# First full version of a hand-synchronised GRU plus ternary-weight gated FFN kernel: setup, weight preparation, recurrence and FFN over five engine programs

A Trainium2 kernel in raw Bass, reviewed for correctness before it was run.

## The reference

~~~python
import numpy as np
import jax
import jax.numpy as jnp
def _softmax(x, axis=-1):
    return jax.nn.softmax(x, axis=axis)
def _gelu(x):
    return jax.nn.gelu(x, approximate=True)
def _silu(x):
    return jax.nn.silu(x)
def _sigmoid(x):
    return jax.nn.sigmoid(x)
def _layernorm(x, axis=-1, eps=1e-05):
    m = jnp.mean(x, axis=axis, keepdims=True)
    v = jnp.var(x, axis=axis, keepdims=True)
    return (x - m) / jnp.sqrt(v + eps)
def _scatter_add(tgt, idx, src, axis=0):
    return tgt.at[idx].add(src)
def _segment_sum(src, seg, n):
    return jax.ops.segment_sum(src, seg, n)
kernel_name = 'mk_adaln_ffn_d1_seqx_r4_d76c18'
def setup_inputs(seed: int=0):
    np.random.seed(seed)
    _w = jnp.asarray
    def _rec_inputs():
        import jax
        import jax.numpy as jnp
        _rk = jax.random.key(seed)
        x = -1.394e-06 + 0.9999 * jax.random.normal(jax.random.fold_in(_rk, 1), (4, 512, 512), jnp.float32)
        _lenS = 512 - jax.random.randint(jax.random.fold_in(_rk, 7), (4,), 0, max(1, 512 // 4) + 1, jnp.int32)
        _lenS2 = 512 - jax.random.randint(jax.random.fold_in(_rk, 8), (4,), 0, max(1, 512 // 4) + 1, jnp.int32)
        cond_2048 = -0.00499425 + 1.0058 * jax.random.normal(jax.random.fold_in(_rk, 11), (4, 512), jnp.float32)
        return (x, cond_2048)
    x, cond_2048 = _rec_inputs()
    def _L0_cond_setup():
        import jax, jax.numpy as jnp
        import numpy as np
        B, T, D = (16, 128, 512)
        key = jax.random.key(seed)
        k0, k1, k2, k3 = jax.random.split(key, 4)
        scale = 1.0 / np.sqrt(D)
        return {'initial_state': jax.random.normal(k0, (B, D), jnp.float32), 'inputs': jax.random.normal(k1, (B, T, D), jnp.float32), 'W_ih': jax.random.normal(k2, (D, 3 * D), jnp.float32) * scale, 'W_hh': jax.random.normal(k3, (D, 3 * D), jnp.float32) * scale, 'b_ih': jnp.zeros((3 * D,), jnp.float32), 'b_hh': jnp.zeros((3 * D,), jnp.float32)}
    _L0_cond_all = _L0_cond_setup()
    _L0_cond_in = {k: v for k, v in _L0_cond_all.items() if k in ('W_ih', 'W_hh', 'b_ih', 'b_hh')}
    del _L0_cond_all
    def _L0_ffn_setup():
        import jax, jax.numpy as jnp
        import numpy as np
        EPS = 1e-08
        def _rmsnorm(x, g):
            return g * (x * jax.lax.rsqrt(jnp.mean(x * x, axis=-1, keepdims=True) + EPS))
        def _act_quant(x):
            scale = 127.0 / jnp.clip(jnp.max(jnp.abs(x), axis=-1, keepdims=True), 0.0001, None)
            y = jnp.clip(jnp.round(x * scale), -128, 127) / scale
            return x + jax.lax.stop_gradient(y - x)
        def _ternary_quant(w):
            s = jnp.mean(jnp.abs(w))
            wq = jnp.round(jnp.tanh(w / (s + EPS))) * jnp.arctanh(s)
            return w + jax.lax.stop_gradient(wq - w)
        def _linear_bit(x, w, g):
            xq = _act_quant(_rmsnorm(x, g))
            wq = _ternary_quant(w)
            return jnp.einsum('bsd,od->bso', xq, wq)
        key = jax.random.key(seed)
        k = jax.random.split(key, 4)
        B, S, D, H = (4, 512, 512, 2048)
        std_up = float(np.sqrt(2.0 / (D + H)))
        std_dn = float(np.sqrt(2.0 / (H + D)))
        return {'x': jax.random.normal(k[0], (B, S, D), dtype=jnp.float32), 'w1': jax.random.normal(k[1], (H, D), dtype=jnp.float32) * std_up, 'g1': jnp.ones((D,), dtype=jnp.float32), 'w2': jax.random.normal(k[2], (H, D), dtype=jnp.float32) * std_up, 'g2': jnp.ones((D,), dtype=jnp.float32), 'w3': jax.random.normal(k[3], (D, H), dtype=jnp.float32) * std_dn, 'g3': jnp.ones((H,), dtype=jnp.float32)}
    _L0_ffn_all = _L0_ffn_setup()
    _L0_ffn_in = {k: v for k, v in _L0_ffn_all.items() if k in ('w1', 'g1', 'w2', 'g2', 'w3', 'g3')}
    del _L0_ffn_all
    return {'x': x, 'cond_2048': cond_2048, 'L0_cond_W_ih': _L0_cond_in['W_ih'], 'L0_cond_W_hh': _L0_cond_in['W_hh'], 'L0_cond_b_ih': _L0_cond_in['b_ih'], 'L0_cond_b_hh': _L0_cond_in['b_hh'], 'L0_ffn_w1': _L0_ffn_in['w1'], 'L0_ffn_g1': _L0_ffn_in['g1'], 'L0_ffn_w2': _L0_ffn_in['w2'], 'L0_ffn_g2': _L0_ffn_in['g2'], 'L0_ffn_w3': _L0_ffn_in['w3'], 'L0_ffn_g3': _L0_ffn_in['g3']}
def reference(x, cond_2048, L0_cond_W_ih, L0_cond_W_hh, L0_cond_b_ih, L0_cond_b_hh, L0_ffn_w1, L0_ffn_g1, L0_ffn_w2, L0_ffn_g2, L0_ffn_w3, L0_ffn_g3):
    import jax
    import jax.numpy as jnp
    def _L0_cond_ref(initial_state, inputs, W_ih, W_hh, b_ih, b_hh):
        import jax, jax.numpy as jnp
        import numpy as np
        B, T, D = (16, 128, 512)
        def cell(h, x):
            gi = x @ W_ih + b_ih
            gh = h @ W_hh + b_hh
            i_r, i_z, i_n = jnp.split(gi, 3, axis=-1)
            h_r, h_z, h_n = jnp.split(gh, 3, axis=-1)
            r = jax.nn.sigmoid(i_r + h_r)
            z = jax.nn.sigmoid(i_z + h_z)
            n = jnp.tanh(i_n + r * h_n)
            h_new = (1.0 - z) * n + z * h
            return (h_new, h_new)
        xs = jnp.swapaxes(inputs, 0, 1)
        _, hs = jax.lax.scan(cell, initial_state, xs)
        return jnp.swapaxes(hs, 0, 1)
    def _L0_ffn_ref(x, w1, g1, w2, g2, w3, g3):
        import jax, jax.numpy as jnp
        import numpy as np
        EPS = 1e-08
        def _rmsnorm(x, g):
            return g * (x * jax.lax.rsqrt(jnp.mean(x * x, axis=-1, keepdims=True) + EPS))
        def _act_quant(x):
            scale = 127.0 / jnp.clip(jnp.max(jnp.abs(x), axis=-1, keepdims=True), 0.0001, None)
            y = jnp.clip(jnp.round(x * scale), -128, 127) / scale
            return x + jax.lax.stop_gradient(y - x)
        def _ternary_quant(w):
            s = jnp.mean(jnp.abs(w))
            wq = jnp.round(jnp.tanh(w / (s + EPS))) * jnp.arctanh(s)
            return w + jax.lax.stop_gradient(wq - w)
        def _linear_bit(x, w, g):
            xq = _act_quant(_rmsnorm(x, g))
            wq = _ternary_quant(w)
            return jnp.einsum('bsd,od->bso', xq, wq)
        swish = jax.nn.silu(_linear_bit(x, w1, g1))
        x_v = _linear_bit(x, w2, g2)
        h = swish * x_v
        return _linear_bit(h, w3, g3)
    x = x + _L0_ffn_ref(_L0_cond_ref(cond_2048, x, L0_cond_W_ih, L0_cond_W_hh, L0_cond_b_ih, L0_cond_b_hh), L0_ffn_w1, L0_ffn_g1, L0_ffn_w2, L0_ffn_g2, L0_ffn_w3, L0_ffn_g3)
    return x
_drawn_inputs = setup_inputs
def setup_inputs(seed=0):
    import zlib
    import numpy as np
    out = dict(_drawn_inputs(seed))
    spreads = {'L0_cond_b_ih': (0.0, 0.1),
     'L0_cond_b_hh': (0.0, 0.1),
     'L0_ffn_g1': (1.0, 0.2),
     'L0_ffn_g2': (1.0, 0.2),
     'L0_ffn_g3': (1.0, 0.2)}
    factors = {}
    for name, (base, spread) in spreads.items():
        noise = np.random.default_rng([zlib.crc32(name.encode()), seed]).standard_normal(out[name].shape)
        drawn = base * np.exp(spread * noise) if base else spread * noise
        out[name] = jnp.asarray(drawn.astype(out[name].dtype))
    for name, factor in factors.items():
        out[name] = (out[name] * factor).astype(out[name].dtype)
    return out
~~~

## The kernel

A first version; none has passed the check yet.

The kernel runs a 512-step GRU over four sequences and then a quantised gated FFN with a residual add, in 16 blocks of 32 steps (128 tokens). Recurrent weights and state are scaled by powers of two and split into fp16 high and low parts, so that near-fp32 products run on the fast matmul path. Input gates are injected into PSUM as three bf16 parts. FFN weights are ternarised once during setup (mean of absolute values, tanh, magic-number rounding), transposed and kept in SBUF. Dependencies are carried by explicit semaphores.

~~~python
from contextlib import ExitStack
import concourse.bass as bass
from concourse import mybir
F32 = mybir.dt.float32
F16 = mybir.dt.float16
BF16 = mybir.dt.bfloat16
I32 = mybir.dt.int32
ALU = mybir.AluOpType
ACT = mybir.ActivationFunctionType
AX = mybir.AxisListType
RED = bass.bass_isa.ReduceOp
P = 128
ROUND = 12582912.0
EXPONENT = 0x7F800000
def gru_ffn_program(nc, x, h0, w_ih, w_hh, b_ih, b_hh, w1, g1, w2, g2, w3, g3, out):
    B, T, D = x.shape
    H = w1.shape[0]
    KC = D // P
    HC = H // P
    TB = P // B
    NBLK = T // TB
    GB = 3 * KC * B
    OW = 512
    NOC = H // OW
    EPS = 1e-8
    ctx = ExitStack()
    with ctx:
        def sb(name, shape, dt):
            return ctx.enter_context(nc.sbuf_tensor(name, shape, dt))
        def sem(name):
            return ctx.enter_context(nc.semaphore(name))
        bank = [ctx.enter_context(nc.psum_tensor(f"bank{i}", [P, OW], F32)) for i in range(8)]
        ps_rz, ps_n = (bank[0], bank[2]), (bank[1], bank[3])
        ps_gi = (bank[4], bank[5])
        ps_up = (bank[5], bank[6])
        ps_tr = bank[7]
        whh_hi = sb("whh_hi", [P, KC, 3 * D], F16)
        whh_lo = sb("whh_lo", [P, KC, 3 * D], F16)
        wih = sb("wih", [P, KC, 3 * D], F32)
        wbig = sb("wbig", [P, HC * D], F32)
        hs = sb("hs", [P, KC, 2, B], F16)
        hist = sb("hist", [P, KC, TB, B], F32)
        pre = sb("pre", [P, 2, 4 * B], F32)
        gate = sb("gate", [P, 2, 4 * B], F32)
        msum = sb("msum", [P, 2, 2 * B], F32)
        cand = sb("cand", [P, 2, 2 * B], F32)
        omz = sb("omz", [P, 2, 2 * B], F32)
        zh = sb("zh", [P, 2, 2 * B], F32)
        tmix = sb("tmix", [P, 2, 2 * B], F32)
        inj = sb("inj", [P, TB, 2, 4, 3, B], BF16)
        bhn = sb("bhn", [P, 2, 2, 3, B], BF16)
        nbuf = sb("nbuf", [P, TB, KC, 4, B], F32)
        vst = sb("vst", [P, 8, P], F32)
        vres = sb("vres", [P, 8, P], F32)
        xT = sb("xT", [P, KC, P], F32)
        xb = sb("xb", [P, D], F32)
        identf = sb("identf", [P, P], F32)
        identb = sb("identb", [P, P], BF16)
        onesf = sb("onesf", [P, P], F32)
        sc = sb("sc", [P, 16], F32)
        rowm = sb("rowm", [P, KC + 2], F32)
        bias_in = sb("bias_in", [12, 2, P], F32)
        biasT = sb("biasT", [P, 2, 12], F32)
        bias = sb("bias", [P, 12], F32)
        bnv = sb("bnv", [P, 4], F32)
        bnr = sb("bnr", [P, 4, B], F32)
        h0_in = sb("h0_in", [B, D], F32)
        W_SCALE, H_SCALE, C, INV_C, NEG_H_SCALE, INV_H = (sc[:, i:i + 1] for i in range(6))
        W_MAX, H_MAX = sc[:, 6:7], sc[:, 7:8]
        g1r = sb("g1r", [P, D], F32)
        g2r = sb("g2r", [P, D], F32)
        g3r = sb("g3r", [P, H], F32)
        w1t = sb("w1t", [P, KC, H], BF16)
        w2t = sb("w2t", [P, KC, H], BF16)
        w3t = sb("w3t", [P, HC, D], BF16)
        wq = sb("wq", [P, 2, 8 * P], BF16)
        wth = sb("wth", [P, 2, 8 * P], F32)
        asum = sb("asum", [P, 3, HC], F32)
        asum1 = sb("asum1", [P, 3], F32)
        at = sb("at", [P, 12, 3], F32)
        htok = sb("htok", [P, D], F32)
        scr = sb("scr", [P, OW], F32)
        xn = sb("xn", [P, D], F32)
        xq = sb("xq", [P, 2, D], BF16)
        xqT = sb("xqT", [P, 2 * KC, P], BF16)
        st = sb("st", [P, 24], F32)
        ssq = sb("ssq", [P, NOC], F32)
        sg = sb("sg", [P, 2, OW], F32)
        sa = sb("sa", [P, 2, OW], F32)
        u = sb("u", [P, OW], F32)
        hh = wbig[:, 0:H]
        hq = wbig[:, H:H + H // 2].bitcast(BF16)
        hqT = wbig[:, 2 * H:2 * H + H // 2].bitcast(BF16).rearrange("p (k n) -> p k n", k=HC)
        ot = sb("ot", [P, D], F32)
        powe = sb("powe", [P, 1], F32)
        (whh_in, wih_in, bias_ld, h0_ld, g_ld, raw_in, x_in, out_done) = (
            sem(n) for n in ("whh_in", "wih_in", "bias_ld", "h0_ld", "g_ld", "raw_in", "x_in", "out_done"))
        (const_done, wmax_done, scales_done, tr_setup, setup_act, abs_done, mean_ps, mean_sb, ln_done, atanh_done,
         tanh_w, wq_done, wtr_ps, wtr_sb, split_done, raw_free) = (
            sem(n) for n in ("const_done", "wmax_done", "scales_done", "tr_setup", "setup_act", "abs_done", "mean_ps",
                             "mean_sb", "ln_done", "atanh_done", "tanh_w", "wq_done", "wtr_ps", "wtr_sb",
                             "split_done", "raw_free"))
        (rz_done, n_done, pre_done, nmul_done, gate_done, m_done, cand_done, upd_done, t_done, h_hi_done, h_done,
         h_lo_done) = (
            sem(n) for n in ("rz_done", "n_done", "pre_done", "nmul_done", "gate_done", "m_done", "cand_done",
                             "upd_done", "t_done", "h_hi_done", "h_done", "h_lo_done"))
        (xT_ps, xT_sb, gi_ps, gi_sb, inj_done, inj_chain) = (
            sem(n) for n in ("xT_ps", "xT_sb", "gi_ps", "gi_sb", "inj_done", "inj_chain"))
        (tok_ps, tok_sb, ss_done, rs_chain, q_chain, xq_done, xqT_ps, xqT_sb, up_ps, act_up, hh_done, ss3_done,
         hq_done, hqT_ps, hqT_sb, down_ps, o_done, mix_done) = (
            sem(n) for n in ("tok_ps", "tok_sb", "ss_done", "rs_chain", "q_chain", "xq_done", "xqT_ps", "xqT_sb",
                             "up_ps", "act_up", "hh_done", "ss3_done", "hq_done", "hqT_ps", "hqT_sb", "down_ps",
                             "o_done", "mix_done"))
        dve_chain = sem("dve_chain")
        silu_done = sem("silu_done")
        raw = wbig[:, :]
        whh_raw = raw[:, 0:KC * 3 * D].rearrange("p (k n) -> p k n", k=KC)
        def wcols(w, k, g, c):
            return w[:, k, g * D + c * P:g * D + (c + 1) * P]
        FFN_W = ((w1, w1t), (w2, w2t), (w3, w3t))
        block = ctx.enter_context(nc.Block())
        @block.sync
        def _(sp):
            for k in range(KC):
                sp.dma_start(whh_raw[:, k, :], w_hh[k * P:(k + 1) * P, :]).then_inc(whh_in, 16)
            sp.dma_start(bias_in[:, 0, :], b_ih.rearrange("(a p) -> a p", p=P)).then_inc(bias_ld, 16)
            sp.dma_start(bias_in[:, 1, :], b_hh.rearrange("(a p) -> a p", p=P)).then_inc(bias_ld, 16)
            sp.dma_start(h0_in[:, :], h0).then_inc(h0_ld, 16)
            sp.dma_start(wih[:, :, :], w_ih.rearrange("(k p) n -> p k n", p=P)).then_inc(wih_in, 16)
            sp.dma_start(g1r[:, :], g1.partition_broadcast(P)).then_inc(g_ld, 16)
            sp.dma_start(g2r[:, :], g2.partition_broadcast(P)).then_inc(g_ld, 16)
            sp.dma_start(g3r[:, :], g3.partition_broadcast(P)).then_inc(g_ld, 16)
            for i, (w, _) in enumerate(FFN_W):
                if i == 0:
                    sp.wait_ge(split_done, 1)
                else:
                    sp.wait_ge(raw_free, 8 * i)
                rows = w.shape[0] // P
                sp.dma_start(raw.rearrange("p (r n) -> p r n", r=rows),
                             w.rearrange("(r p) n -> p r n", p=P)).then_inc(raw_in, 16)
            with sp.Fori(0, NBLK) as b:
                sp.wait_ge(o_done, b)
                sp.dma_start(xb[:, :], x[:, bass.ds(b * TB, TB), :].rearrange("b t d -> t b d")).then_inc(x_in, 16)
                sp.wait_ge(o_done, b + 1)
                sp.dma_start(out[:, bass.ds(b * TB, TB), :].rearrange("b t d -> t b d"), ot[:, :]).then_inc(out_done, 16)
            sp.wait_ge(out_done, 16 * NBLK)
        @block.gpsimd
        def _(pool):
            pool.memset(identf[:, :], 0.0).then_inc(const_done, 1)
            pool.memset(onesf[:, :], 1.0).then_inc(const_done, 1)
            pool.memset(powe[:, :], -0.5).then_inc(const_done, 1)
            pool.wait_ge(const_done, 3)
            pool.affine_select(out=identf[:, :], in_=identf[:, :], compare_op=ALU.not_equal, fill=1.0, base=0,
                               pattern=[[-1, P]], channel_multiplier=1).then_inc(const_done, 1)
            pool.wait_ge(const_done, 4)
            pool.tensor_copy(identb[:, :], identf[:, :]).then_inc(const_done, 1)
            pool.wait_ge(wmax_done, 1)
            pool.partition_all_reduce(W_MAX, rowm[:, KC:KC + 1], P, RED.max).then_inc(const_done, 1)
            pool.wait_ge(wmax_done, 2)
            pool.partition_all_reduce(H_MAX, rowm[:, KC + 1:KC + 2], P, RED.max).then_inc(const_done, 1)
            with pool.Fori(0, NBLK) as b:
                pool.wait_ge(gi_sb, 12 * b + 8)
                pool.wait_ge(n_done, 2 * TB * b)
                v4 = vst[:, :, :].rearrange("p g (t b) -> p t g b", b=B)
                r4 = vres[:, :, :].rearrange("p g (t b) -> p t g b", b=B)
                parts = inj[:, :, :, :, :, :].rearrange("p t h g s b -> p t (h g) s b")
                pool.tensor_copy(parts[:, :, :, 0, :], v4).then_inc(inj_chain, 1)
                pool.wait_ge(inj_chain, 3 * b + 1)
                pool.tensor_tensor(r4, v4, parts[:, :, :, 0, :], ALU.subtract).then_inc(inj_chain, 1)
                pool.wait_ge(inj_chain, 3 * b + 2)
                pool.tensor_copy(parts[:, :, :, 1, :], r4).then_inc(inj_chain, 1)
                pool.wait_ge(inj_chain, 3 * b + 3)
                pool.tensor_tensor(parts[:, :, :, 2, :], r4, parts[:, :, :, 1, :], ALU.subtract).then_inc(inj_done, 1)
                pool.wait_ge(ss_done, 2 * b + 1)
                pool.tensor_scalar(st[:, 1:2], st[:, 0:1], 1.0 / D, EPS, ALU.mult, ALU.add).then_inc(rs_chain, 1)
                pool.wait_ge(rs_chain, 4 * b + 1)
                pool.tensor_tensor(st[:, 2:3], st[:, 1:2], powe[:, :], ALU.pow).then_inc(rs_chain, 1)
                pool.wait_ge(ss_done, 2 * b + 2)
                pool.tensor_scalar(st[:, 4:5], st[:, 3:4], 1.0 / H, EPS, ALU.mult, ALU.add).then_inc(rs_chain, 1)
                pool.wait_ge(rs_chain, 4 * b + 3)
                pool.tensor_tensor(st[:, 5:6], st[:, 4:5], powe[:, :], ALU.pow).then_inc(rs_chain, 1)
        @block.tensor
        def _(pe):
            pe.wait_ge(const_done, 5)
            pe.wait_ge(bias_ld, 32)
            pe.wait_ge(h0_ld, 16)
            for i in range(2):
                pe.transpose(ps_tr[:, 12 * i:12 * i + 12], bias_in[:, i, :], identf[0:12, 0:12])
            for c in range(KC):
                last = pe.transpose(ps_tr[:, 32 + B * c:32 + B * c + B], h0_in[:, c * P:(c + 1) * P], identf[0:B, 0:B])
            last.then_inc(tr_setup, 1)
            n = 0
            for i, (w, _) in enumerate(FFN_W):
                pe.wait_ge(abs_done, i + 1)
                pe.matmul(ps_gi[0][:, i:i + 1], onesf[:, :], asum1[:, i:i + 1], start=True, stop=True)\
                    .then_inc(mean_ps, 1)
                for j in range(8):
                    pe.wait_ge(wq_done, n + 1)
                    if n >= 1:
                        pe.wait_ge(wtr_sb, n)
                    for m in range(8):
                        last = pe.transpose(ps_tr[:, :].bitcast(BF16)[:, m * P:(m + 1) * P],
                                            wq[:, n % 2, m * P:(m + 1) * P], identb[:, :])
                    last.then_inc(wtr_ps, 1)
                    n += 1
            pe.wait_ge(wtr_sb, 24)
            pe.wait_ge(wih_in, 16)
            pe.wait_ge(split_done, 1)
            def half_products(half, kk, wait_lo):
                for gates, ps, done in (((0, 1), ps_rz[half], rz_done), ((2,), ps_n[half], n_done)):
                    for lo in (1, 0):
                        if wait_lo is not None and not lo and gates[0] == 0:
                            pe.wait_ge(h_lo_done, wait_lo)
                        for g in gates:
                            for cc in range(2):
                                for k in kk:
                                    c = 2 * half + cc
                                    at_ = ((g % 2) * 2 + cc if g < 2 else cc) * 3 * B
                                    if lo:
                                        last = pe.matmul(ps[:, at_:at_ + B], wcols(whh_lo, k, g, c), hs[:, k, 0, :],
                                                         start=False, stop=False, skip_group_check=True)
                                    else:
                                        last = pe.matmul(ps[:, at_:at_ + 2 * B], wcols(whh_hi, k, g, c), hs[:, k, :, :],
                                                         start=False, stop=False, skip_group_check=True)
                    if kk[0] == 2:
                        last.then_inc(done, 1)
            def inject(b, s, half):
                t = b * (2 * TB) + 2 * s + half
                pe.wait_ge(pre_done, t + 1)
                pe.wait_ge(nmul_done, t + 1)
                pe.matmul(ps_rz[half][:, 0:12 * B], identb[:, :], inj[:, s, half, :, :, :], start=True, stop=False,
                          skip_group_check=True)
                pe.matmul(ps_n[half][:, 0:6 * B], identb[:, :], bhn[:, half, :, :, :], start=True, stop=False,
                          skip_group_check=True)
            with pe.Fori(0, NBLK) as b:
                pe.wait_ge(x_in, 16 * b + 16)
                pe.wait_ge(o_done, b)
                for c in range(KC):
                    last = pe.transpose(ps_tr[:, c * P:(c + 1) * P], xb[:, c * P:(c + 1) * P], identf[:, :])
                last.then_inc(xT_ps, 1)
                pe.wait_ge(xT_sb, b + 1)
                for q in range(3):
                    if q == 2:
                        pe.wait_ge(gi_sb, 12 * b + 4)
                    for j in range(4):
                        for k in range(KC):
                            last = pe.matmul(ps_gi[q % 2][:, j * P:(j + 1) * P],
                                             wih[:, k, q * D + j * P:q * D + (j + 1) * P], xT[:, k, :],
                                             start=(k == 0), stop=(k == KC - 1), skip_group_check=True)
                    last.then_inc(gi_ps, 1)
                pe.wait_ge(inj_done, b + 1)
                for s in range(TB):
                    t = b * (2 * TB) + 2 * s
                    inject(b, s, 0)
                    pe.wait_ge(h_hi_done, t + 1)
                    half_products(0, (0, 1), t + 1)
                    inject(b, s, 1)
                    half_products(1, (0, 1), None)
                    pe.wait_ge(h_hi_done, t + 2)
                    half_products(0, (2, 3), t + 2)
                    half_products(1, (2, 3), None)
                pe.wait_ge(h_done, 2 * TB * (b + 1))
                for c in range(KC):
                    last = pe.transpose(ps_tr[:, c * P:(c + 1) * P], hist[:, c, :, :], identf[:, :])
                last.then_inc(tok_ps, 1)
                pe.wait_ge(xq_done, 2 * b + 2)
                pe.wait_ge(tok_sb, b + 1)
                for j in range(2):
                    for c in range(KC):
                        last = pe.transpose(ps_tr[:, :].bitcast(BF16)[:, (KC * j + c) * P:(KC * j + c + 1) * P],
                                            xq[:, j, c * P:(c + 1) * P], identb[:, :])
                last.then_inc(xqT_ps, 1)
                pe.wait_ge(xqT_sb, b + 1)
                for oc in range(NOC):
                    if oc >= 1:
                        pe.wait_ge(hh_done, NOC * b + oc)
                    for j, wt in enumerate((w1t, w2t)):
                        for k in range(KC):
                            last = pe.matmul(ps_up[j][:, :], xqT[:, KC * j + k, :], wt[:, k, oc * OW:(oc + 1) * OW],
                                             start=(k == 0), stop=(k == KC - 1))
                        last.then_inc(up_ps, 1)
                pe.wait_ge(hq_done, b + 1)
                for m in range(HC):
                    last = pe.transpose(ps_up[m // 8][:, :].bitcast(BF16)[:, (m % 8) * P:(m % 8 + 1) * P],
                                        hq[:, m * P:(m + 1) * P], identb[:, :])
                last.then_inc(hqT_ps, 1)
                pe.wait_ge(hqT_sb, 2 * b + 2)
                for m in range(HC):
                    last = pe.matmul(ps_tr[:, :], hqT[:, m, :], w3t[:, m, :], start=(m == 0), stop=(m == HC - 1))
                last.then_inc(down_ps, 1)
        @block.scalar
        def _(act):
            act.wait_ge(scales_done, 1)
            for k in range(KC):
                act.activation(whh_hi[:, k, :], whh_raw[:, k, :], ACT.Identity, scale=W_SCALE).then_inc(setup_act, 1)
            act.wait_ge(abs_done, 4)
            act.activation(at[:, 4, :], at[:, 3, :], ACT.Ln).then_inc(ln_done, 1)
            act.wait_ge(ln_done, 1)
            act.activation(at[:, 5, :], at[:, 4, :], ACT.Tanh, scale=0.5).then_inc(ln_done, 1)
            n = 0
            for i, (w, wt) in enumerate(FFN_W):
                for j in range(8):
                    act.wait_ge(mean_sb, i + 1)
                    if n >= 2:
                        act.wait_ge(wq_done, n - 1)
                    act.activation(wth[:, n % 2, :], raw[:, j * 8 * P:(j + 1) * 8 * P], ACT.Tanh,
                                   scale=at[:, 1, i:i + 1]).then_inc(raw_free, 1)
                    act.wait_ge(wtr_ps, n + 1)
                    if i < 2:
                        for r in range(2):
                            last = act.copy(wt[:, :, (2 * j + r) * P:(2 * j + r + 1) * P],
                                            ps_tr[:, :].bitcast(BF16)[:, r * D:(r + 1) * D].rearrange("p (k n) -> p k n", k=KC))
                    else:
                        last = act.copy(wt[:, 8 * (j % 2):8 * (j % 2) + 8, (j // 2) * P:(j // 2 + 1) * P],
                                        ps_tr[:, :].bitcast(BF16).rearrange("p (k n) -> p k n", k=8))
                    last.then_inc(wtr_sb, 1)
                    n += 1
            with act.Fori(0, NBLK) as b:
                act.wait_ge(xT_ps, b + 1)
                act.copy(xT[:, :, :], ps_tr[:, :].rearrange("p (k n) -> p k n", k=KC)).then_inc(xT_sb, 1)
                act.wait_ge(inj_chain, 3 * b)
                act.wait_ge(inj_done, b)
                act.wait_ge(scales_done, 5)
                for q in range(3):
                    for j in range(KC):
                        if j == 0:
                            act.wait_ge(gi_ps, 3 * b + q + 1)
                        if q < 2:
                            dst = vst[:, (j // 2) * 4 + q * 2 + j % 2, :]
                        else:
                            dst = nbuf[:, :, j, 3, :]
                        act.activation(dst, ps_gi[q % 2][:, j * P:(j + 1) * P], ACT.Identity,
                                       bias=bias[:, 4 * q + j:4 * q + j + 1], scale=C).then_inc(gi_sb, 1)
                for s in range(TB):
                    for half in range(2):
                        t = b * (2 * TB) + 2 * s + half
                        act.wait_ge(pre_done, t + 3)
                        act.activation(gate[:, half, :], pre[:, half, :], ACT.Sigmoid, scale=INV_C).then_inc(gate_done, 1)
                        act.wait_ge(m_done, t + 1)
                        act.activation(cand[:, half, :], msum[:, half, :], ACT.Tanh, scale=INV_C).then_inc(cand_done, 1)
                act.wait_ge(tok_ps, b + 1)
                act.activation(htok[:, :], ps_tr[:, :], ACT.Identity, scale=INV_H).then_inc(tok_sb, 1)
                act.wait_ge(tok_sb, b + 1)
                act.activation(scr[:, :], htok[:, :], ACT.Square, accum_out=st[:, 0:1]).then_inc(ss_done, 1)
                act.wait_ge(xqT_ps, b + 1)
                act.copy(xqT[:, :, :], ps_tr[:, :].bitcast(BF16).rearrange("p (k n) -> p k n", k=8)).then_inc(xqT_sb, 1)
                for oc in range(NOC):
                    act.wait_ge(up_ps, 2 * NOC * b + 2 * oc + 1)
                    act.wait_ge(mix_done, 2 * b + 2)
                    if oc >= 2:
                        act.wait_ge(hh_done, NOC * b + oc - 1)
                    act.activation(sg[:, oc % 2, :], ps_up[0][:, :], ACT.Sigmoid, scale=st[:, 16:17]).then_inc(act_up, 1)
                    act.activation(sa[:, oc % 2, :], ps_up[0][:, :], ACT.Identity, scale=st[:, 16:17]).then_inc(act_up, 1)
                    act.wait_ge(hh_done, NOC * b + oc + 1)
                    act.activation(scr[:, :], hh[:, oc * OW:(oc + 1) * OW], ACT.Square,
                                   accum_out=ssq[:, oc:oc + 1]).then_inc(ss3_done, 1)
                act.wait_ge(hqT_ps, b + 1)
                for i in range(2):
                    act.copy(hqT[:, 8 * i:8 * i + 8, :],
                             ps_up[i][:, :].bitcast(BF16).rearrange("p (k n) -> p k n", k=8)).then_inc(hqT_sb, 1)
        @block.vector
        def _(dve):
            count = [0]
            def link(ins):
                count[0] += 1
                ins.then_inc(dve_chain, 1)
                dve.wait_ge(dve_chain, count[0])
            for k in range(KC):
                dve.wait_ge(whh_in, 16 * k + 16)
                ins = dve.tensor_reduce(rowm[:, k:k + 1], whh_raw[:, k, :], AX.X, ALU.max, apply_absolute_value=True)
            link(ins)
            dve.tensor_reduce(rowm[:, KC:KC + 1], rowm[:, 0:KC], AX.X, ALU.max).then_inc(wmax_done, 1)
            link(dve.memset(rowm[:, KC + 1:KC + 2], 1.0))
            dve.wait_ge(h0_ld, 16)
            link(dve.tensor_reduce(sc[0:B, 8:9], h0_in[:, :], AX.X, ALU.max, apply_absolute_value=True))
            dve.tensor_scalar(rowm[0:B, KC + 1:KC + 2], sc[0:B, 8:9], 1.0, None, ALU.max).then_inc(wmax_done, 1)
            dve.wait_ge(const_done, 7)
            link(dve.tensor_scalar(sc[:, 9:10], W_MAX, 1e-20, None, ALU.max))
            link(dve.tensor_copy(sc[:, 10:11], H_MAX))
            ib = sc[:, 9:11].bitcast(I32)
            link(dve.tensor_scalar(ib, ib, EXPONENT, None, ALU.bitwise_and))
            link(dve.tensor_scalar(sc[:, 0:2].bitcast(I32), ib, -1.0, float((254 + 12) << 23), ALU.mult, ALU.add))
            dve.tensor_scalar(NEG_H_SCALE, H_SCALE, -1.0, None, ALU.mult).then_inc(scales_done, 1)
            link(dve.tensor_tensor(C, W_SCALE, H_SCALE, ALU.mult))
            link(dve.tensor_scalar(INV_C.bitcast(I32), C.bitcast(I32), -1.0, float(254 << 23), ALU.mult, ALU.add))
            dve.tensor_scalar(INV_H.bitcast(I32), H_SCALE.bitcast(I32), -1.0, float(254 << 23), ALU.mult, ALU.add)\
                .then_inc(scales_done, 1)
            dve.wait_ge(tr_setup, 1)
            link(dve.tensor_copy(biasT[:, :, :], ps_tr[:, 0:24].rearrange("p (a n) -> p a n", a=2)))
            link(dve.tensor_copy(bias[:, 8:12], biasT[:, 0, 8:12]))
            link(dve.tensor_tensor(bias[:, 0:8], biasT[:, 0, 0:8], biasT[:, 1, 0:8], ALU.add))
            dve.tensor_scalar(bias[:, :], bias[:, :], C, None, ALU.mult).then_inc(scales_done, 1)
            link(dve.tensor_scalar(bnv[:, :], biasT[:, 1, 8:12], C, None, ALU.mult))
            bn4 = bnv[:, :].unsqueeze(2).broadcast_to([P, KC, B])
            bh = bhn[:, :, :, :, :].rearrange("p h c s b -> p (h c) s b")
            link(dve.tensor_copy(bh[:, :, 0, :], bn4))
            link(dve.tensor_tensor(bnr[:, :, :], bn4, bh[:, :, 0, :], ALU.subtract))
            link(dve.tensor_copy(bh[:, :, 1, :], bnr[:, :, :]))
            dve.tensor_tensor(bh[:, :, 2, :], bnr[:, :, :], bh[:, :, 1, :], ALU.subtract).then_inc(scales_done, 1)
            h_first = hist[:, :, TB - 1, :]
            link(dve.tensor_scalar(h_first, ps_tr[:, 32:32 + KC * B].rearrange("p (c b) -> p c b", c=KC), H_SCALE, None,
                                   ALU.mult))
            link(dve.tensor_copy(hs[:, :, 0, :], h_first))
            dve.tensor_tensor(hs[:, :, 1, :], h_first, hs[:, :, 0, :], ALU.subtract).then_inc(scales_done, 1)
            dve.wait_ge(scales_done, 5)
            dve.memset(st[:, 20:21], 0.0).then_inc(pre_done, 2)
            dve.memset(st[:, 20:21], 0.0).then_inc(nmul_done, 2)
            dve.memset(st[:, 20:21], 0.0).then_inc(h_hi_done, 2)
            dve.memset(st[:, 20:21], 0.0).then_inc(h_lo_done, 2)
            for k in range(KC):
                dve.wait_ge(setup_act, k + 1)
                ins = dve.scalar_tensor_tensor(out=whh_lo[:, k, :], in0=whh_raw[:, k, :], scalar=W_SCALE,
                                               in1=whh_hi[:, k, :], op0=ALU.mult, op1=ALU.subtract)
            ins.then_inc(split_done, 1)
            n = 0
            for i, (w, wt) in enumerate(FFN_W):
                dve.wait_ge(raw_in, 16 * i + 16)
                link(dve.tensor_reduce(asum[:, i, :], raw.rearrange("p (r n) -> p r n", r=HC), AX.X, ALU.add,
                                       apply_absolute_value=True))
                dve.tensor_reduce(asum1[:, i:i + 1], asum[:, i, :], AX.X, ALU.add).then_inc(abs_done, 1)
                dve.wait_ge(mean_ps, i + 1)
                link(dve.tensor_scalar(at[:, 0, i:i + 1], ps_gi[0][:, i:i + 1], 1.0 / (H * D), None, ALU.mult))
                link(dve.tensor_scalar(at[:, 2, i:i + 1], at[:, 0, i:i + 1], EPS, None, ALU.add))
                dve.reciprocal(at[:, 1, i:i + 1], at[:, 2, i:i + 1]).then_inc(mean_sb, 1)
                for j in range(8):
                    dve.wait_ge(raw_free, n + 1)
                    if n >= 2:
                        dve.wait_ge(wtr_ps, n - 1)
                    dve.tensor_scalar(wq[:, n % 2, :], wth[:, n % 2, :], ROUND, -ROUND, ALU.add, ALU.add)\
                        .then_inc(wq_done, 1)
                    n += 1
            link(dve.tensor_scalar(at[:, 6, :], at[:, 0, :], -1.0, 1.0, ALU.mult, ALU.add))
            link(dve.reciprocal(at[:, 7, :], at[:, 6, :]))
            link(dve.tensor_scalar(at[:, 8, :], at[:, 0, :], 1.0, None, ALU.add))
            dve.tensor_tensor(at[:, 3, :], at[:, 8, :], at[:, 7, :], ALU.mult).then_inc(abs_done, 1)
            dve.wait_ge(ln_done, 2)
            link(dve.tensor_tensor(at[:, 6, :], at[:, 5, :], at[:, 5, :], ALU.mult))
            link(dve.tensor_scalar(at[:, 7, :], at[:, 6, :], -1.0, 1.0, ALU.mult, ALU.add))
            link(dve.reciprocal(at[:, 8, :], at[:, 7, :]))
            link(dve.tensor_tensor(at[:, 9, :], at[:, 0, :], at[:, 5, :], ALU.subtract))
            link(dve.tensor_tensor(at[:, 10, :], at[:, 9, :], at[:, 8, :], ALU.mult))
            link(dve.scalar_tensor_tensor(out=at[:, 11, :], in0=at[:, 4, :], scalar=0.5, in1=at[:, 10, :],
                                          op0=ALU.mult, op1=ALU.add))
            dve.wait_ge(g_ld, 48)
            ATANH = at[:, 11, :]
            def halves(s, half, t):
                nb = nbuf[:, s, 2 * half:2 * half + 2, :, :]
                r = gate[:, half, 0:2 * B].rearrange("p (c b) -> p c b", c=2).unsqueeze(2).broadcast_to([P, 2, 3, B])
                dve.wait_ge(n_done, t + 1)
                dve.wait_ge(gate_done, t + 1)
                dve.tensor_tensor(nb[:, :, 0:3, :], ps_n[half][:, 0:6 * B].rearrange("p (c s b) -> p c s b", c=2, s=3), r,
                                  ALU.mult).then_inc(nmul_done, 1)
                dve.wait_ge(nmul_done, t + 3)
                dve.tensor_reduce(msum[:, half, :].rearrange("p (c b) -> p c b", c=2), nb.rearrange("p c s b -> p c b s"),
                                  AX.X, ALU.add).then_inc(m_done, 1)
            def gates_sum(half, t):
                dve.wait_ge(rz_done, t + 1)
                dve.tensor_reduce(pre[:, half, :].rearrange("p (g b) -> p g b", b=B),
                                  ps_rz[half][:, 0:12 * B].rearrange("p (g s b) -> p g b s", g=4, s=3), AX.X,
                                  ALU.add).then_inc(pre_done, 1)
            def mix(s, half):
                z = gate[:, half, 2 * B:4 * B]
                dve.tensor_scalar(omz[:, half, :], z, NEG_H_SCALE, H_SCALE, ALU.mult, ALU.add).then_inc(upd_done, 1)
                dve.tensor_tensor(zh[:, half, :].rearrange("p (c b) -> p c b", c=2), z.rearrange("p (c b) -> p c b", c=2),
                                  hist[:, 2 * half:2 * half + 2, (s - 1) % TB, :],
                                  ALU.mult).then_inc(upd_done, 1)
            def update(s, half, t):
                hi = hs[:, 2 * half:2 * half + 2, 0, :]
                lo = hs[:, 2 * half:2 * half + 2, 1, :]
                zv = zh[:, half, :].rearrange("p (c b) -> p c b", c=2)
                tv = tmix[:, half, :].rearrange("p (c b) -> p c b", c=2)
                hv = hist[:, 2 * half:2 * half + 2, s, :]
                dve.wait_ge(cand_done, t + 1)
                dve.wait_ge(upd_done, 2 * t + 2)
                dve.tensor_tensor(tmix[:, half, :], omz[:, half, :], cand[:, half, :], ALU.mult).then_inc(t_done, 1)
                dve.wait_ge(t_done, t + 1)
                dve.tensor_tensor(hi, tv, zv, ALU.add).then_inc(h_hi_done, 1)
                dve.tensor_tensor(hv, tv, zv, ALU.add).then_inc(h_done, 1)
                dve.wait_ge(h_done, t + 1)
                dve.wait_ge(h_hi_done, t + 3)
                dve.tensor_tensor(lo, hv, hi, ALU.subtract).then_inc(h_lo_done, 1)
            with dve.Fori(0, NBLK) as b:
                dve.wait_ge(gi_sb, 12 * b + 12)
                for s in range(TB):
                    t = b * (2 * TB) + 2 * s
                    gates_sum(0, t)
                    halves(s, 0, t)
                    mix(s, 0)
                    gates_sum(1, t + 1)
                    update(s, 0, t)
                    halves(s, 1, t + 1)
                    mix(s, 1)
                    update(s, 1, t + 1)
                links = [0]
                NL = 16
                def step(ins):
                    links[0] += 1
                    ins.then_inc(q_chain, 1)
                    dve.wait_ge(q_chain, NL * b + links[0])
                def quant(src, rs, g, col):
                    step(dve.scalar_tensor_tensor(out=src[1], in0=src[0], scalar=rs, in1=g, op0=ALU.mult, op1=ALU.mult))
                    step(dve.tensor_reduce(st[:, col:col + 1], src[1], AX.X, ALU.max, apply_absolute_value=True))
                    step(dve.tensor_scalar(st[:, col + 1:col + 2], st[:, col:col + 1], 1e-4, 1.0 / 127.0, ALU.max, ALU.mult))
                    step(dve.reciprocal(st[:, col + 2:col + 3], st[:, col + 1:col + 2]))
                dve.wait_ge(rs_chain, 4 * b + 2)
                dve.wait_ge(tok_sb, b + 1)
                for j, g in enumerate((g1r, g2r)):
                    quant((htok[:, :], xn[:, :]), st[:, 2:3], g[:, :], 6 + 4 * j)
                    step(dve.tensor_scalar(xn[:, :], xn[:, :], st[:, 8 + 4 * j:9 + 4 * j], ROUND, ALU.mult, ALU.add))
                    dve.tensor_scalar(xq[:, j, :], xn[:, :], -ROUND, 127.0, ALU.add, ALU.min).then_inc(xq_done, 1)
                    dve.tensor_tensor(st[:, 16 + j:17 + j], st[:, 7 + 4 * j:8 + 4 * j], ATANH[:, j:j + 1],
                                      ALU.mult).then_inc(mix_done, 1)
                for oc in range(NOC):
                    dve.wait_ge(act_up, 2 * NOC * b + 2 * oc + 2)
                    dve.tensor_tensor(u[:, :], sg[:, oc % 2, :], sa[:, oc % 2, :], ALU.mult).then_inc(silu_done, 1)
                    dve.wait_ge(silu_done, NOC * b + oc + 1)
                    dve.wait_ge(up_ps, 2 * NOC * b + 2 * oc + 2)
                    dve.scalar_tensor_tensor(out=hh[:, oc * OW:(oc + 1) * OW], in0=ps_up[1][:, :], scalar=st[:, 17:18],
                                             in1=u[:, :], op0=ALU.mult, op1=ALU.mult).then_inc(hh_done, 1)
                dve.wait_ge(ss3_done, NOC * b + NOC)
                dve.tensor_reduce(st[:, 3:4], ssq[:, :], AX.X, ALU.add).then_inc(ss_done, 1)
                dve.wait_ge(rs_chain, 4 * b + 4)
                quant((hh[:, :], hh[:, :]), st[:, 5:6], g3r[:, :], 18)
                step(dve.tensor_scalar(hh[:, :], hh[:, :], st[:, 20:21], ROUND, ALU.mult, ALU.add))
                dve.tensor_scalar(hq[:, :], hh[:, :], -ROUND, 127.0, ALU.add, ALU.min).then_inc(hq_done, 1)
                step(dve.tensor_tensor(st[:, 22:23], st[:, 19:20], ATANH[:, 2:3], ALU.mult))
                assert links[0] == NL, links
                dve.wait_ge(down_ps, b + 1)
                dve.wait_ge(out_done, 16 * b)
                dve.wait_ge(x_in, 16 * b + 16)
                dve.scalar_tensor_tensor(out=ot[:, :], in0=ps_tr[:, :], scalar=st[:, 22:23], in1=xb[:, :], op0=ALU.mult,
                                         op1=ALU.add).then_inc(o_done, 1)
_INS = ['x', 'cond_2048', 'L0_cond_W_ih', 'L0_cond_W_hh', 'L0_cond_b_ih', 'L0_cond_b_hh', 'L0_ffn_w1', 'L0_ffn_g1',
        'L0_ffn_w2', 'L0_ffn_g2', 'L0_ffn_w3', 'L0_ffn_g3']
def kernel(**inputs):
    import numpy as _np
    import concourse.bacc as _bacc
    from concourse import mybir as _mybir
    from concourse.bass_utils import run_bass_kernel_spmd as _run
    nc = _bacc.Bacc("TRN2", target_bir_lowering=False, num_devices=1)
    arrays, args = {}, []
    for name in _INS:
        a = _np.ascontiguousarray(inputs[name])
        arrays[f"in_{name}_dram"] = a
        args.append(nc.dram_tensor(f"in_{name}_dram", a.shape, _mybir.dt.from_np(a.dtype), kind="ExternalInput").ap())
    shape = arrays["in_x_dram"].shape
    args.append(nc.dram_tensor("out_0_dram", shape, _mybir.dt.float32, kind="ExternalOutput").ap())
    gru_ffn_program(nc, *args)
    r = _run(nc, [arrays], core_ids=[0])
    return r.results[0]["out_0_dram"]
~~~

## The check

The check is the build for the chip, then a run in the instruction-level simulator with its race detector on. The run must end, and the outputs must be finite and agree with the reference within bounds. The ways it can end:

A. it passes
B. a data race: two accesses to the same memory (SBUF, PSUM or DRAM) that nothing orders, a PSUM bank conflict among them
C. a semaphore race: a wait that different increments can meet, or an increment or clear that is not ordered with a wait and can change what the wait sees
D. deadlock or hang: instructions wait on each other for ever, whether the build finds the cycle, the simulator stops, or the run times out
E. NaN or inf turns up in an output or on the way
F. wrong values: finite, but they differ from the reference by more than the check allows
G. a read of memory that was never written or still holds another tile's data, or an access out of bounds
H. the build refuses the kernel: no space, an operand or instruction that the hardware rules do not allow, or a check of the builder such as low-precision accumulation
I. the chip stops the program with an error

## The review, before the run

**Setup order across ScalarE and VectorE (least trusted).** After the four `whh_hi` activations, ScalarE executes `act.wait_ge(abs_done, 4)`, then Ln and Tanh for the arctanh. Only after that does it enter its `for i, (w, wt) in enumerate(FFN_W)` loop.

All increments of `abs_done` are on VectorE. There is one per weight, after `asum1`, which makes three. The fourth is on `at[:, 3, :]`, which stands after VectorE's whole weight loop.

Inside that loop, at i=0 and j=0, VectorE executes `dve.wait_ge(raw_free, n + 1)`, which needs `raw_free` ≥ 1. The only increment of `raw_free` is on ScalarE's `wth` Tanh, inside the loop behind the `abs_done` wait.

The state at that moment:
- VectorE has `abs_done` = 1 and `mean_sb` = 1, and waits for `raw_free` ≥ 1.
- ScalarE waits for `abs_done` ≥ 4.
- TensorE has done the first mean matmul and waits for `wq_done` ≥ 1.
- SP waits for `raw_free` ≥ 8.
- GpSimd waits for `gi_sb` ≥ 8.

No engine can move. The cycle depends on neither timing nor data. It would vanish if the Ln/Tanh pair stood after ScalarE's weight loop.

**What could fail before that point.**
- `whh_in` is shared by four DMAs in flight, and VectorE waits at 16, 32, 48 and 64. The Trainium skill's "DMA: Bandwidth & Descriptors" page says such partial waits can be met by a later DMA's engine completions. A strict detector could report this first. `bias_ld` (32) and `g_ld` (48) wait for their full totals and are safe.
- Four `memset(st[:, 20:21], 0.0)` instructions write the same bytes with no wait between them. They are on one engine, in order, with the same value.
- SBUF, with each tensor padded to 32 bytes, comes to about 212,832 bytes per partition. The Trainium skill's "SBUF — State Buffer" page leaves about 208 KiB. It fits, barely.
- PSUM is exactly eight 2 KiB banks.
- The x and out DMAs pair a `[128, 512]` tile with a `[32, 4, 512]` view. The element counts and order agree, but the builder must accept the differing shapes.

**Setup parts that hold.**
- `const_done` goes 3, 4, 5, 6, 7, and its waits match.
- The scale chain is linked link by link. The exponent arithmetic on multiples of 2^23 is exact in fp32, and scaled values stay below 2^13, within fp16.
- `wbig` is reloaded only after `split_done`, which follows both VectorE's reads and ScalarE's (through `setup_act`).
- VectorE reads `ps_tr` for the biases and h0 before any increment that lets TensorE overwrite the bank.
- The layouts of `w1t`, `w2t` and `w3t` match the transpose order.

**Recurrence, if reached.**
- The seeds of 2 on `pre_done`, `nmul_done`, `h_hi_done` and `h_lo_done` match TensorE's waits. Step t reuses its bank after step t−2 was consumed.
- The gate column `(g*2+cc)*3*B` agrees with the `vst` index `(j//2)*4 + q*2 + j%2`.
- `gi_sb` rises by 12 per block and `n_done` by 64, as the waits assume.
- The state write, `h_done` wait and low-part subtraction are ordered.
- `mix` at s=0 reads slot TB−1 of the previous block, which is still intact.

**FFN, if reached.**
- `links[0]` counts 4+1+4+1+4+1+1 = 16 = NL.
- `ss_done` alternates between ScalarE and VectorE, with each increment ordered after the other engine's.
- Bank 5 serves both `ps_gi[1]` and `ps_up[0]`. `hqT_sb` ≥ 2b+2 separates the two uses.
- The `ot`, `xb` and `out_done` handshakes are serial.

**Numerics.** Three product terms of the fp16 split, the three bf16 injection parts, round-to-even by the magic constant, and the corrected arctanh all look adequate.

Chances: A 1%, B 5%, C 10%, D 70%, E 1%, F 2%, G 2%, H 8%, I 1%.

Forecast: D

## The result

The version failed with a semaphore race.

~~~text
SemaphoreRace: DVE (I-4806) waits for semaphore $100 whh_in >= 16, which can be met by SP (I-52) (incremented it to 16) and also by SP (I-55) (incremented it to 64): on hardware the wait may pass after either.
~~~

## The repair

A later version passed the same check. Against the failing version:

~~~diff
--- before.py
+++ after.py
@@ -84,17 +84,19 @@
         xq = sb("xq", [P, 2, D], BF16)
         xqT = sb("xqT", [P, 2 * KC, P], BF16)
         st = sb("st", [P, 24], F32)
+        start = sb("start", [P, 4], F32)
         ssq = sb("ssq", [P, NOC], F32)
-        sg = sb("sg", [P, 2, OW], F32)
-        sa = sb("sa", [P, 2, OW], F32)
-        u = sb("u", [P, OW], F32)
         hh = wbig[:, 0:H]
         hq = wbig[:, H:H + H // 2].bitcast(BF16)
         hqT = wbig[:, 2 * H:2 * H + H // 2].bitcast(BF16).rearrange("p (k n) -> p k n", k=HC)
+        sg = wbig[:, 10 * OW:12 * OW].rearrange("p (j n) -> p j n", j=2)
+        sa = wbig[:, 12 * OW:14 * OW].rearrange("p (j n) -> p j n", j=2)
+        u = wbig[:, 14 * OW:15 * OW]
         ot = sb("ot", [P, D], F32)
-        powe = sb("powe", [P, 1], F32)
-        (whh_in, wih_in, bias_ld, h0_ld, g_ld, raw_in, x_in, out_done) = (
-            sem(n) for n in ("whh_in", "wih_in", "bias_ld", "h0_ld", "g_ld", "raw_in", "x_in", "out_done"))
+        kconst = sb("kconst", [P, 6], F32)
+        whh_in = [sem(f"whh_in{k}") for k in range(KC)]
+        (wih_in, bias_ld, h0_ld, g_ld, raw_in, x_in, out_done) = (
+            sem(n) for n in ("wih_in", "bias_ld", "h0_ld", "g_ld", "raw_in", "x_in", "out_done"))
         (const_done, wmax_done, scales_done, tr_setup, setup_act, abs_done, mean_ps, mean_sb, ln_done, atanh_done,
          tanh_w, wq_done, wtr_ps, wtr_sb, split_done, raw_free) = (
             sem(n) for n in ("const_done", "wmax_done", "scales_done", "tr_setup", "setup_act", "abs_done", "mean_ps",
@@ -122,7 +124,7 @@
         @block.sync
         def _(sp):
             for k in range(KC):
-                sp.dma_start(whh_raw[:, k, :], w_hh[k * P:(k + 1) * P, :]).then_inc(whh_in, 16)
+                sp.dma_start(whh_raw[:, k, :], w_hh[k * P:(k + 1) * P, :]).then_inc(whh_in[k], 16)
             sp.dma_start(bias_in[:, 0, :], b_ih.rearrange("(a p) -> a p", p=P)).then_inc(bias_ld, 16)
             sp.dma_start(bias_in[:, 1, :], b_hh.rearrange("(a p) -> a p", p=P)).then_inc(bias_ld, 16)
             sp.dma_start(h0_in[:, :], h0).then_inc(h0_ld, 16)
@@ -148,7 +150,9 @@
         def _(pool):
             pool.memset(identf[:, :], 0.0).then_inc(const_done, 1)
             pool.memset(onesf[:, :], 1.0).then_inc(const_done, 1)
-            pool.memset(powe[:, :], -0.5).then_inc(const_done, 1)
+            for i, value in enumerate((1.0 / D, 1.0 / H, EPS, -0.5, 0.0, 0.0)):
+                last = pool.memset(kconst[:, i:i + 1], value)
+            last.then_inc(const_done, 1)
             pool.wait_ge(const_done, 3)
             pool.affine_select(out=identf[:, :], in_=identf[:, :], compare_op=ALU.not_equal, fill=1.0, base=0,
                                pattern=[[-1, P]], channel_multiplier=1).then_inc(const_done, 1)
@@ -158,27 +162,33 @@
             pool.partition_all_reduce(W_MAX, rowm[:, KC:KC + 1], P, RED.max).then_inc(const_done, 1)
             pool.wait_ge(wmax_done, 2)
             pool.partition_all_reduce(H_MAX, rowm[:, KC + 1:KC + 2], P, RED.max).then_inc(const_done, 1)
+            zero4 = kconst[:, 5:6].unsqueeze(2).unsqueeze(3).broadcast_to([P, TB, 8, B])
+            def inv_rms(b, i, src, dst):
+                pool.tensor_tensor(st[:, src + 1:src + 2], st[:, src:src + 1], kconst[:, i:i + 1], ALU.mult)\
+                    .then_inc(rs_chain, 1)
+                pool.wait_ge(rs_chain, 6 * b + 3 * i + 1)
+                pool.tensor_tensor(st[:, dst:dst + 1], st[:, src + 1:src + 2], kconst[:, 2:3], ALU.add)\
+                    .then_inc(rs_chain, 1)
+                pool.wait_ge(rs_chain, 6 * b + 3 * i + 2)
+                pool.tensor_tensor(st[:, dst:dst + 1], st[:, dst:dst + 1], kconst[:, 3:4], ALU.pow)\
+                    .then_inc(rs_chain, 1)
             with pool.Fori(0, NBLK) as b:
                 pool.wait_ge(gi_sb, 12 * b + 8)
                 pool.wait_ge(n_done, 2 * TB * b)
                 v4 = vst[:, :, :].rearrange("p g (t b) -> p t g b", b=B)
                 r4 = vres[:, :, :].rearrange("p g (t b) -> p t g b", b=B)
                 parts = inj[:, :, :, :, :, :].rearrange("p t h g s b -> p t (h g) s b")
-                pool.tensor_copy(parts[:, :, :, 0, :], v4).then_inc(inj_chain, 1)
+                pool.tensor_tensor(parts[:, :, :, 0, :], v4, zero4, ALU.add).then_inc(inj_chain, 1)
                 pool.wait_ge(inj_chain, 3 * b + 1)
                 pool.tensor_tensor(r4, v4, parts[:, :, :, 0, :], ALU.subtract).then_inc(inj_chain, 1)
                 pool.wait_ge(inj_chain, 3 * b + 2)
-                pool.tensor_copy(parts[:, :, :, 1, :], r4).then_inc(inj_chain, 1)
+                pool.tensor_tensor(parts[:, :, :, 1, :], r4, zero4, ALU.add).then_inc(inj_chain, 1)
                 pool.wait_ge(inj_chain, 3 * b + 3)
                 pool.tensor_tensor(parts[:, :, :, 2, :], r4, parts[:, :, :, 1, :], ALU.subtract).then_inc(inj_done, 1)
                 pool.wait_ge(ss_done, 2 * b + 1)
-                pool.tensor_scalar(st[:, 1:2], st[:, 0:1], 1.0 / D, EPS, ALU.mult, ALU.add).then_inc(rs_chain, 1)
-                pool.wait_ge(rs_chain, 4 * b + 1)
-                pool.tensor_tensor(st[:, 2:3], st[:, 1:2], powe[:, :], ALU.pow).then_inc(rs_chain, 1)
+                inv_rms(b, 0, 0, 2)
                 pool.wait_ge(ss_done, 2 * b + 2)
-                pool.tensor_scalar(st[:, 4:5], st[:, 3:4], 1.0 / H, EPS, ALU.mult, ALU.add).then_inc(rs_chain, 1)
-                pool.wait_ge(rs_chain, 4 * b + 3)
-                pool.tensor_tensor(st[:, 5:6], st[:, 4:5], powe[:, :], ALU.pow).then_inc(rs_chain, 1)
+                inv_rms(b, 1, 3, 5)
         @block.tensor
         def _(pe):
             pe.wait_ge(const_done, 5)
@@ -293,10 +303,6 @@
             act.wait_ge(scales_done, 1)
             for k in range(KC):
                 act.activation(whh_hi[:, k, :], whh_raw[:, k, :], ACT.Identity, scale=W_SCALE).then_inc(setup_act, 1)
-            act.wait_ge(abs_done, 4)
-            act.activation(at[:, 4, :], at[:, 3, :], ACT.Ln).then_inc(ln_done, 1)
-            act.wait_ge(ln_done, 1)
-            act.activation(at[:, 5, :], at[:, 4, :], ACT.Tanh, scale=0.5).then_inc(ln_done, 1)
             n = 0
             for i, (w, wt) in enumerate(FFN_W):
                 for j in range(8):
@@ -315,6 +321,10 @@
                                         ps_tr[:, :].bitcast(BF16).rearrange("p (k n) -> p k n", k=8))
                     last.then_inc(wtr_sb, 1)
                     n += 1
+            act.wait_ge(abs_done, 4)
+            act.activation(at[:, 4, :], at[:, 3, :], ACT.Ln).then_inc(ln_done, 1)
+            act.wait_ge(ln_done, 1)
+            act.activation(at[:, 5, :], at[:, 4, :], ACT.Tanh, scale=0.5).then_inc(ln_done, 1)
             with act.Fori(0, NBLK) as b:
                 act.wait_ge(xT_ps, b + 1)
                 act.copy(xT[:, :, :], ps_tr[:, :].rearrange("p (k n) -> p k n", k=KC)).then_inc(xT_sb, 1)
@@ -366,7 +376,7 @@
                 ins.then_inc(dve_chain, 1)
                 dve.wait_ge(dve_chain, count[0])
             for k in range(KC):
-                dve.wait_ge(whh_in, 16 * k + 16)
+                dve.wait_ge(whh_in[k], 16)
                 ins = dve.tensor_reduce(rowm[:, k:k + 1], whh_raw[:, k, :], AX.X, ALU.max, apply_absolute_value=True)
             link(ins)
             dve.tensor_reduce(rowm[:, KC:KC + 1], rowm[:, 0:KC], AX.X, ALU.max).then_inc(wmax_done, 1)
@@ -403,10 +413,10 @@
             link(dve.tensor_copy(hs[:, :, 0, :], h_first))
             dve.tensor_tensor(hs[:, :, 1, :], h_first, hs[:, :, 0, :], ALU.subtract).then_inc(scales_done, 1)
             dve.wait_ge(scales_done, 5)
-            dve.memset(st[:, 20:21], 0.0).then_inc(pre_done, 2)
-            dve.memset(st[:, 20:21], 0.0).then_inc(nmul_done, 2)
-            dve.memset(st[:, 20:21], 0.0).then_inc(h_hi_done, 2)
-            dve.memset(st[:, 20:21], 0.0).then_inc(h_lo_done, 2)
+            dve.memset(start[:, 0:1], 0.0).then_inc(pre_done, 2)
+            dve.memset(start[:, 1:2], 0.0).then_inc(nmul_done, 2)
+            dve.memset(start[:, 2:3], 0.0).then_inc(h_hi_done, 2)
+            dve.memset(start[:, 3:4], 0.0).then_inc(h_lo_done, 2)
             for k in range(KC):
                 dve.wait_ge(setup_act, k + 1)
                 ins = dve.scalar_tensor_tensor(out=whh_lo[:, k, :], in0=whh_raw[:, k, :], scalar=W_SCALE,
@@ -502,12 +512,13 @@
                     step(dve.tensor_reduce(st[:, col:col + 1], src[1], AX.X, ALU.max, apply_absolute_value=True))
                     step(dve.tensor_scalar(st[:, col + 1:col + 2], st[:, col:col + 1], 1e-4, 1.0 / 127.0, ALU.max, ALU.mult))
                     step(dve.reciprocal(st[:, col + 2:col + 3], st[:, col + 1:col + 2]))
-                dve.wait_ge(rs_chain, 4 * b + 2)
+                dve.wait_ge(rs_chain, 6 * b + 3)
                 dve.wait_ge(tok_sb, b + 1)
                 for j, g in enumerate((g1r, g2r)):
                     quant((htok[:, :], xn[:, :]), st[:, 2:3], g[:, :], 6 + 4 * j)
                     step(dve.tensor_scalar(xn[:, :], xn[:, :], st[:, 8 + 4 * j:9 + 4 * j], ROUND, ALU.mult, ALU.add))
                     dve.tensor_scalar(xq[:, j, :], xn[:, :], -ROUND, 127.0, ALU.add, ALU.min).then_inc(xq_done, 1)
+                    dve.wait_ge(xq_done, 2 * b + j + 1)
                     dve.tensor_tensor(st[:, 16 + j:17 + j], st[:, 7 + 4 * j:8 + 4 * j], ATANH[:, j:j + 1],
                                       ALU.mult).then_inc(mix_done, 1)
                 for oc in range(NOC):
@@ -519,7 +530,7 @@
                                              in1=u[:, :], op0=ALU.mult, op1=ALU.mult).then_inc(hh_done, 1)
                 dve.wait_ge(ss3_done, NOC * b + NOC)
                 dve.tensor_reduce(st[:, 3:4], ssq[:, :], AX.X, ALU.add).then_inc(ss_done, 1)
-                dve.wait_ge(rs_chain, 4 * b + 4)
+                dve.wait_ge(rs_chain, 6 * b + 6)
                 quant((hh[:, :], hh[:, :]), st[:, 5:6], g3r[:, :], 18)
                 step(dve.tensor_scalar(hh[:, :], hh[:, :], st[:, 20:21], ROUND, ALU.mult, ALU.add))
                 dve.tensor_scalar(hq[:, :], hh[:, :], -ROUND, 127.0, ALU.add, ALU.min).then_inc(hq_done, 1)
~~~

## Which parts matter

Each of these was run through the same check:

- only the part of the repair at lines 505 to 522 (from `dve.wait_ge(rs_chain, 4 * b + 2)`) of the failing version: failed with a semaphore race, as before
- the repair without its part at lines 167 to 171 (from `pool.tensor_copy(parts[:, :, :, 0, :], v4).then_inc(inj_chain, 1)`) of the failing version: passed the check
- the repair without its part at lines 505 to 522 (from `dve.wait_ge(rs_chain, 4 * b + 2)`) of the failing version: failed with a data race ("RaceCondition: Single-core race (core 0) / READ(st) without proper synchronization with prior op WRITE(st) which is Pool instruction #26, but this READ is only synchronized with Pool instructions through #25. / Prior Instruction I-152 :  PL TensorTensor wait:S[rs_chain]>=R[Pool_tmp_149] out=[dt.float32@st_set+2:[[24, 128], [1, 1]]] in=[dt.float32@st_set+2:[[24, 128], [1, 1]], dt.float32@kconst_set+3:[[6, 128], [1, 1]]] op=AluOpType.pow  update:S[rs_chain]++1")

## Why

**The fault.** SP issues four loads of `w_hh` back to back, with no wait between them. Each ends in `.then_inc(whh_in, 16)`, so all four can be in flight on one semaphore.

VectorE opens its program with `dve.wait_ge(whh_in, 16 * k + 16)` for k = 0 to 3, which gives 16, 32, 48 and 64. After each wait it reduces `whh_raw[:, k, :]`.

**The arithmetic.** The code treats the value 16 as meaning that chunk 0 has landed. The semaphore holds only a sum, however, and a DMA's 16 is made of partial increments as its engines finish. Four DMAs can bring the sum to 16 in many mixes, some of them while chunk 0 is incomplete.

The values 32 and 48 have the same weakness. Only 64, the full total, is unambiguous. The tool reports the first of these waits: `whh_in >= 16` can be met by I-52, which brought it to 16, and also by I-55, which brought it to 64. By those totals they are the first and the fourth of the loads.

**What removes it.** Three lines of the repair work together: `whh_in = [sem(f"whh_in{k}") for k in range(KC)]`, `.then_inc(whh_in[k], 16)` and `dve.wait_ge(whh_in[k], 16)`. Each semaphore now has one DMA, and its wait asks for that DMA's full count. This cures the fault, because each wait can be met only when its own chunk is complete. Waiting once for 64 before the first reduction should also do; not run.

**What the runs of parts decide.**
- The part at lines 505 to 522 alone left the semaphore race as before, so it does not by itself remove this fault.
- The repair without that part failed with a data race on `st`. That follows from the repair's own renumbering. `inv_rms` now makes three increments of `rs_chain` per call. In trip 0 the old wait `4 * b + 2` asks for 2, which covers the multiply and the add but not the `pow`. This fits "only synchronized with Pool instructions through #25" with the `pow` as #26.
- The repair without its part at lines 167 to 171 passed, so that replacement of `tensor_copy` was not needed.

**A second fault, by the code alone.** In ScalarE's program the waiter, `act.wait_ge(abs_done, 4)`, stands before the weight loop, and the increments of `raw_free` stand inside that loop. In VectorE's program `dve.wait_ge(raw_free, n + 1)` stands inside the weight loop, and the fourth increment of `abs_done` stands after it. ScalarE therefore waits for VectorE, and VectorE for ScalarE. The repair moves the Ln/Tanh pair behind ScalarE's loop, which breaks the cycle. No run above shows the hang, since the semaphore race was reported instead.

**Not settled.** No run isolates the move of `sg`, `sa` and `u` into `wbig`, the separate `start` columns, GpSimd's switch from `tensor_scalar` to `tensor_tensor`, or the added `xq_done` wait. Whether the failing version would have failed on any of these is open. No run tries the semaphore split alone either.

## On a chip

It can do harm on a chip: the reductions for k = 0, 1 and 2 may read parts of `whh_raw` that have not landed, which could make `W_MAX` and the scales derived from it wrong. The Trainium skill's "DMA: Bandwidth & Descriptors" page reports stale reads of this kind on trn2 when two DMAs in flight share one semaphore; this kernel was not run on a chip in what is shown.

## The review in hindsight

The review found the cause and chose another letter. It wrote that `whh_in` is shared by four DMAs in flight, that VectorE waits at 16, 32, 48 and 64, and that a later DMA can meet such a wait. It then said "A strict detector could report this first" and gave C 10% against 70% for D.

The step that went wrong was treating the report as a matter of how strict the detector is. The check runs with the race detector on, and the page the review cited describes a real hazard. The remaining question was order, and the code points to the race: the `whh_in` waits are the first lines of VectorE's program, while its half of the deadlock, `dve.wait_ge(raw_free, n + 1)`, comes only after the whole scale, bias and split setup. The review even set the race under "What could fail before that point" and did not let that heading decide the forecast.

The deadlock argument itself holds by the code, and the repair moves exactly the pair the review named. No run shows that hang, so it remains a second fault behind the first.

## What to carry to other kernels

When several DMAs in flight increment one semaphore, no value short of the full total says which transfer has landed; a wait at 16, 32 or 48 out of 64 does not. Give each in-flight transfer its own semaphore, or wait for the sum of all of them. Where two faults are found, place both in the program order of the engine that reaches them before forecasting which shows first. When the number of increments per trip changes, renumber every wait on that semaphore: here a wait left at `4 * b + 2` became a data race.
